# A change to a kernel

A Trainium2 kernel in raw Bass. Each change is traced through the code before it is run; then its result is given, and at the end why.

## The inputs

The reference program's inputs, by name, type and shape:

~~~text
x: float32 [16, 128, 128]
ctx_1024: float32 [16, 77, 128]
mask_1x1xSxS_ik0: int32 [1, 1, 128, 128]
L0_xattn_sa_qw: float32 [128, 128]
L0_xattn_sa_qb: float32 [128]
L0_xattn_sa_kw: float32 [128, 128]
L0_xattn_sa_kb: float32 [128]
L0_xattn_sa_vw: float32 [128, 128]
L0_xattn_sa_vb: float32 [128]
L0_xattn_sa_ow: float32 [128, 128]
L0_xattn_sa_ob: float32 [128]
L0_xattn_ca_qw: float32 [128, 128]
L0_xattn_ca_qb: float32 [128]
L0_xattn_ca_kw: float32 [128, 128]
L0_xattn_ca_kb: float32 [128]
L0_xattn_ca_vw: float32 [128, 128]
L0_xattn_ca_vb: float32 [128]
L0_xattn_ca_ow: float32 [128, 128]
L0_xattn_ca_ob: float32 [128]
L0_xattn_w1: float32 [128, 512]
L0_xattn_b1: float32 [512]
L0_xattn_w2: float32 [512, 128]
L0_xattn_b2: float32 [128]
L0_xattn_g1: float32 [128]
L0_xattn_be1: float32 [128]
L0_xattn_g2: float32 [128]
L0_xattn_be2: float32 [128]
L0_xattn_g3: float32 [128]
L0_xattn_be3: float32 [128]
L1_xattn_gamma: float32 [128]
L1_xattn_beta: float32 [128]
~~~

## The kernel

This version passes the check below. Parts that the changes do not touch are left out, as marked.

~~~python
from contextlib import ExitStack
import concourse.bass as bass
from concourse import mybir
F32 = mybir.dt.float32
BF16 = mybir.dt.bfloat16
I32 = mybir.dt.int32
ALU = mybir.AluOpType
ACT = mybir.ActivationFunctionType
AX_X = mybir.AxisListType.X
AX_XY = mybir.AxisListType.XY
P = 128
NH = 16
HD = 8
UNITS = 4
RH = 4
RG = 2
JJ = 2
HALVES = 2
RP = P // RG
G = 2
MASKED = -float(2 ** 48)
LN_EPS = 1e-5
DEN_EPS = 1e-6
VW = 32
C_SQB, C_SKB, C_CQB, C_CKB, C_B1, C_G1, C_E1, C_G2, C_E2, C_G3, C_E3 = 0, 1, 2, 3, 4, 8, 9, 10, 11, 12, 13
C_SVB, C_CVB = 14, 15
N_COLS = 16
R_SOB, R_COB, R_B2, R_G1, R_E1, R_G2, R_E2, R_G3, R_E3, R_GAM, R_BET = range(11)
N_ROWS = 11
W_SQ, W_SK, W_SV, W_CK, W_SO, W_CO, W_CQ, W_CV, W_1, W_2 = 0, 1, 2, 3, 4, 5, 6, 7, 8, 12
N_W = 16
def decoder_layer_kernel(nc, x, x_t, ctx_n, ctx_t, mask_q, mask_k, weights, cols, rows, ident, out):
    B, S, D = x.shape
    SK = ctx_n.shape[1]
    NG = B // G
    NF = 4
    SCALE = 1.0 / float(HD) ** 0.5
    KLEN = {"s": S, "c": SK}
    CT = 4
    K_COPIES = {"s": 2, "c": 3}
    NEXT, SELF, CROSS, TAIL, LAST = -1, 0, 1, 2, 3
    def static(i):
        return isinstance(i, int)
    def on(i, first):
        return 0 <= i - first < NG if static(i) else True
    def begun(i, first):
        return min(max(i - first, 0), NG) if static(i) else i - first
# ... lines 48 to 51 left out
    JOB_STAGES = [SELF, SELF, CROSS, CROSS]
    def job_index(i, k):
        return count(i, JOB_STAGES, k)
    def schedule(i, k):
        def job(at, back=0):
            if at >= 4:
                return job(at - 4, back - 1)
            if at < 0:
                return job(at + 4, back + 1)
            first = JOB_STAGES[at]
            if not on(i - back, first):
                return None
            return ("s" if first == SELF else "c", at % 2, i - back - first, job_index(i - back, at))
        return job(k), job(k + 1), job(k - 1), job(k - 2)
    PROJ_USES = [
        ("yc0", TAIL, 0, 0), ("cv", CROSS, 0, 1), ("sqk", NEXT, 0, 2),
        ("yc1", TAIL, 1, 0), ("h01", TAIL, 1, 1), ("h23", TAIL, 1, 2), ("ff", TAIL, 1, 4),
        ("ys0", SELF, 2, 0), ("kv", TAIL, 2, 1), ("svck", NEXT, 2, 2), ("yt", TAIL, 2, 4),
        ("ys1", SELF, 3, 0), ("cq", SELF, 3, 2), ("la", TAIL, 3, 2)]
    USE_NAMES = [name for name, *_ in PROJ_USES]
    def bank_of(name):
        return USE_NAMES.index(name) % 2
    def use_index(i, name):
        bank = bank_of(name)
        return count(i, [stage for _, stage, *_ in PROJ_USES[bank::2]], USE_NAMES[bank::2].index(name))
    def uses_at(i, k, u):
        return [name for name, stage, *at in PROJ_USES if tuple(at) == (k, u) and on(i, stage)]
    def wait_reuse(eng, sem, value):
        if not static(value) or value > 0:
            eng.wait_ge(sem, value)
    def run_iterations(iteration):
        for i in range(NEXT, NG + LAST):
            iteration(i)
    with ExitStack() as ctx:
        def sb(name, shape, dt=F32):
            return ctx.enter_context(nc.sbuf_tensor(name, shape, dt))
        def psum(name, shape, dt=F32):
            return ctx.enter_context(nc.psum_tensor(name, shape, dt))
        def sem(name):
            return ctx.enter_context(nc.semaphore(name))
# ... lines 92 to 107 left out
        out_bias = sb("out_bias", [P, 2, P])
        x_all = sb("x_all", [P, B, D])
        r0 = sb("r0", [P, B, D])
# ... lines 111 to 118 left out
        for kind in "sc":
# ... lines 120 to 132 left out
        rden = sb("rden", [P, 2, NH])
# ... lines 134 to 163 left out
        var_l = sb("var_l", [P, G])
        rstd_l = sb("rstd_l", [P, G])
        y4 = sb("y4", [P, G, D])
        y4_g = sb("y4_g", [P, G, D])
        s1_ps = [psum(f"s1_ps{n}", [P, RH * S]) for n in range(2)]
        s2_ps = [psum(f"s2_ps{n}", [P, RH * S]) for n in range(2)]
        av_ps = psum("av_ps", [P, 2 * S])
        post_ps = psum("post_ps", [P, 4, S])
        proj_ps = [psum(f"proj_ps{n}", [P, RH * S]) for n in range(2)]
        names = """w_first w_second w_rest cols_in rows_in ident_in mask_in xall_in xt_loaded0 xt_loaded1 ct_loaded0 ct_loaded1 ct_loaded2 ct_loaded3 cn_loaded
            stored
            id_set bias_set masks_set unit_set zeros_set wide_clear half_set r0_ready resb_set vb_ready fold_ready fold_read
            s1_ready max_done nm_hi nm_ready nmt_ready maxt_ready s2_ready exp_done av_ready av_copied
            pvt_ready rden_ready att_ready attt_ps attt_ready o_ready xpost_ready st_ready mv_ready var_ready
            rstd_ready yn_ready yg_ready res_ready
            proj_full0 proj_read0 proj_full1 proj_read1
            hi_sqk hi_cq hi_ck spread_sq spread_sk spread_cq spread_ck
            st3_ready mv3_ready var3_ready rstd3_ready y3_ready y3g_ready r3_ready
            relq_ready expq_ready phiq_ready relk_ready expk_ready phik_ready
            den_ready rec4_ready st4_ready mv4_ready var4_ready rstd4_ready y4_ready y4g_ready out_ready"""
        M = {n: sem(n) for n in names.split()}
        nmt_ps = post_ps[:, 2, 0:S // 2].bitcast(BF16)
        def wait_full(eng, i, name):
            eng.wait_ge(M[f"proj_full{bank_of(name)}"], use_index(i, name) + 1)
        def wait_read(eng, i, name):
            eng.wait_ge(M[f"proj_read{bank_of(name)}"], use_index(i, name) + 1)
        def full(name):
            return M[f"proj_full{bank_of(name)}"]
        def read(name):
            return M[f"proj_read{bank_of(name)}"]
        def wait_spread(eng, key, g):
            eng.wait_ge(M["spread_" + key], 16 * (4 * JJ if key[1] == "q" else 4) * (g + 1))
        def part_of(key, s):
            return (lo if (s // 2 if key[1] == "q" else s % 2) else hi)[key]
        def s2_done(eng, kind, g):
            if g >= 0:
                eng.wait_ge(M["s2_ready"], UNITS * (job_index(g, 2) if kind == "s" else job_index(g + 1, 4)))
        def spread_k(eng, kind, g):
            if kind == "s":
# ... lines 203 to 211 left out
        def _(sp):
            def load_xt(g):
                sp.dma_start(xt_in[:, g % 2, :, :], x_t[bass.ds(g, 1)].rearrange("a p b n -> (a p) b n")).then_inc(
                    M[f"xt_loaded{g % 2}"], 16)
            def spread_q(i, name, kind, g):
                wait_read(sp, i, name)
                if g < 2:
                    sp.wait_ge(M["wide_clear"], 1 if kind == "s" else 2)
                s2_done(sp, kind, g - 2)
                for s in range(4):
# ... lines 222 to 226 left out
            def load_ct(g):
                sp.dma_start(ct_in[:, g % CT, :, :], ctx_t[bass.ds(g, 1)].rearrange("a p b n -> (a p) b n")).then_inc(
                    M[f"ct_loaded{g % CT}"], 16)
            def settle():
                sp.nop(nofuse=True)
            load_xt(0)
            sp.dma_start(w_sb[:, 0:2, :], weights[:, 0:2, :]).then_inc(M["w_first"], 16)
            sp.dma_start(mask_q_i[:], mask_q).then_inc(M["mask_in"], 16)
            sp.dma_start(w_sb[:, 2:6, :], weights[:, 2:6, :]).then_inc(M["w_second"], 16)
            load_ct(0)
            def late_loads():
                load_xt(1)
                load_ct(1)
                sp.dma_start(row_sb[:], rows.unsqueeze(0).to_broadcast([P, N_ROWS, P])).then_inc(M["rows_in"], 16)
                sp.dma_start(x_all[:], x.rearrange("b p d -> p b d")).then_inc(M["xall_in"], 16)
                sp.dma_start(w_sb[:, 6:N_W, :], weights[:, 6:N_W, :]).then_inc(M["w_rest"], 16)
            def iteration(i):
                if i > NEXT and on(i + 1, NEXT):
                    wait_full(sp, i - 1, "svck")
                    settle()
                    load_xt(i - NEXT + 1)
                    if i + 2 >= CT:
                        wait_full(sp, i - 1, "cv")
                        settle()
                    load_ct(i - NEXT + 1)
                if on(i, TAIL):
                    wait_reuse(sp, M["phik_ready"], i - TAIL)
                    settle()
                    if not static(i) or i > TAIL:
                        wait_read(sp, i - 1, "kv")
                    settle()
                    sp.dma_start(cn_in[:, :, 0:D], ctx_n[bass.ds((i - TAIL) * G, G)].rearrange(
                        "b k d -> k b d")).then_inc(M["cn_loaded"], 16)
                if on(i, NEXT):
                    spread_q(i, "sqk", "s", i - NEXT)
                    if i > NEXT:
                        spread_k(sp, "s", i - NEXT)
                    else:
                        late_loads()
                if on(i, LAST):
                    g = i - LAST
                    sp.wait_ge(M["out_ready"], g + 1)
                    settle()
                    sp.dma_start(out[bass.ds(g * G, G)].rearrange("b p d -> p b d"),
                                 o_all[:, bass.ds(g * G, G), :]).then_inc(M["stored"], 16)
                if on(i, NEXT):
                    wait_read(sp, i, "svck")
                    spread_k(sp, "c", i - NEXT)
                if on(i, SELF):
                    spread_q(i, "cq", "c", i - SELF)
            run_iterations(iteration)
            sp.wait_ge(M["stored"], 16 * NG)
        @block.tensor
        def _(pe):
            pe.wait_ge(M["w_first"], 16)
            def query_major(kind, b, g, job, h):
                n = KLEN[kind]
                if h == 0:
                    wait_spread(pe, kind + "q", g)
                    wait_spread(pe, kind + "k", g)
                wait_reuse(pe, M["max_done"], job * UNITS + RG * h)
                if kind == "s":
                    for r in range(RG):
                        nc.tensor.matmul(s1_ps[r][:, :], id_b[:], bias_q[:].unsqueeze(1).to_broadcast([P, RH, n]),
                                         start=True, stop=False, skip_group_check=True)
                for uu in range(2):
                    u = 2 * h + uu
                    for jj in range(JJ):
                        for r in range(RG):
                            rows = slice(RP * r, RP * (r + 1))
                            at = (uu * JJ + jj) * n
                            last = nc.tensor.matmul(s1_ps[r][:, at:at + n], wide[kind][rows, g % 2, jj, u, b, :],
                                                    rows_k[kind][rows, g % K_COPIES[kind], u, b, :],
                                                    start=(kind == "c"), stop=True, skip_group_check=True)
                            if uu == 1 and jj == JJ - 1:
                                last.then_inc(M["s1_ready"], 1)
            def transpose_max(job):
                pe.wait_ge(M["nm_ready"], job + 1)
                wait_reuse(pe, M["maxt_ready"], job)
                wait_reuse(pe, M["xpost_ready"], job - 2)
                nc.tensor.transpose(nmt_ps, nm_parts[:], id_b[:]).then_inc(M["nmt_ready"], 1)
            def key_major(kind, b, g, job, h):
                n = KLEN[kind]
                wait_reuse(pe, M["exp_done"], job * UNITS + RG * h)
                if kind == "s":
                    for r in range(RG):
                        nc.tensor.matmul(s2_ps[r][:, :], id_b[:], bias_k[:].unsqueeze(1).to_broadcast([P, RH, S]),
                                         start=True, stop=False, skip_group_check=True)
                for uu in range(2):
                    u = 2 * h + uu
                    for r in range(RG):
                        rows = slice(RP * r, RP * (r + 1))
                        nc.tensor.matmul(s2_ps[r][0:n, uu * JJ * S:(uu + 1) * JJ * S],
                                         rows_k[kind][rows, g % K_COPIES[kind], u, b, :],
                                         wide[kind][rows, g % 2, :, u, b, :],
                                         start=(kind == "c" and uu == 0), stop=False, skip_group_check=True)
                if h == 0:
                    pe.wait_ge(M["maxt_ready"], job + 1)
                for uu in range(2):
                    u = 2 * h + uu
                    for r in range(RG):
                        rows = slice(RP * r, RP * (r + 1))
                        last = nc.tensor.matmul(s2_ps[r][0:n, uu * JJ * S:(uu + 1) * JJ * S],
                                                unit_sel[rows, u, 0:n], max_x[rows, b, :, :],
                                                start=False, stop=True, skip_group_check=True)
                        if uu == 1:
                            last.then_inc(M["s2_ready"], 1)
            def times_v(i, kind, b, g, job, half):
                if half == 0:
                    if job == 0:
                        pe.wait_ge(M["fold_read"], 1)
                    wait_reuse(pe, M["av_copied"], job)
                    if b == 0:
                        wait_read(pe, i if kind == "c" else i - 1, "cv" if kind == "c" else "svck")
                pe.wait_ge(M["exp_done"], job * UNITS + RG * (half + 1))
                for u in (2 * half, 2 * half + 1):
                    a, rr = u // 2, u % 2
                    for r in range(RH):
                        last = nc.tensor.matmul(av_ps[32 * r:32 * r + VW, rr * S:(rr + 1) * S],
                                                v_aug[kind][:, b, u, r, :],
                                                probs[0:KLEN[kind], half, r // JJ, rr, r % JJ, :],
                                                start=(u == 0), stop=(a == 1), skip_group_check=True)
                last.then_inc(M["av_ready"], 1)
            def post_transpose_pv(kind, b, g, job):
                pe.wait_ge(M["av_copied"], job + 1)
                wait_reuse(pe, M["xpost_ready"], job)
                for rr in range(2):
                    last = nc.tensor.transpose(post_ps[:, rr, :], av_sb[:, b, rr * S:(rr + 1) * S], id_f[:])
                last.then_inc(M["pvt_ready"], 1)
            def post_transpose_att(kind, b, g, job):
                pe.wait_ge(M["att_ready"], job + 1)
                nc.tensor.transpose(post_ps[:, 2, :], att[:, b, :], id_f[:]).then_inc(M["attt_ps"], 1)
            def post_project(kind, b, g, job):
                pe.wait_ge(M["attt_ready"], job + 1)
                nc.tensor.matmul(post_ps[:, 3, :], att_t[:, b, :], w_sb[:, W_SO if kind == "s" else W_CO, :],
                                 start=True, stop=True).then_inc(M["o_ready"], 1)
# ... lines 363 to 420 left out
            def light_work(i, k, u):
                prev_y = schedule(i, k)[3]
                for name in uses_at(i, k, u):
                    if name[0] == "y" and name != "yt":
                        transpose_y(i, name, prev_y[3])
                    elif name == "cv":
                        project_v(open_bank(i, "cv"), W_CV, ct_in[:, (i - CROSS) % CT, :, :], SK).then_inc(full("cv"), 1)
                    elif name == "svck":
                        g = i - NEXT
                        if static(i) and i == NEXT:
                            pe.wait_ge(M["w_second"], 16)
                        pe.wait_ge(M[f"ct_loaded{g % CT}"], 16 * (g // CT + 1))
                        bank = open_bank(i, "svck")
                        project_v(bank, W_SV, xt_in[:, g % 2, :, :], S)
                        project_t(bank, W_CK, ct_in[:, g % CT, :, :], G * S, G * SK).then_inc(full("svck"), 1)
                        if static(i) and i == NEXT:
                            fold_value_bias()
                    elif name == "sqk":
                        pe.wait_ge(M[f"xt_loaded{(i - NEXT) % 2}"], 16 * ((i - NEXT) // 2 + 1))
                        project_qk(i, "sqk", W_SQ, W_SK, xt_in[:, (i - NEXT) % 2, :, :], S)
                    elif name == "cq":
                        wait_read(pe, i, "ys0")
                        wait_read(pe, i, "ys1")
                        project_t(open_bank(i, "cq"), W_CQ, x1_t[:], 0, G * S).then_inc(full("cq"), 1)
                    elif name == "h01":
                        wait_read(pe, i, "yc0")
                        wait_read(pe, i, "yc1")
                        mlp_up(i, "h01", 0)
                    elif name == "h23":
                        mlp_up(i, "h23", 2)
                    elif name == "ff":
                        mlp_down(i)
                    elif name == "kv":
                        context_kv(i)
                    elif name == "yt":
                        transpose_y3(i)
                    elif name == "la":
                        linear_attention(i)
            def iteration(i):
                if static(i) and i == SELF:
                    pe.wait_ge(M["w_rest"], 16)
                for k in range(4):
                    cur, nxt, prev, _ = schedule(i, k)
                    if static(i) and i == NEXT and k == 3:
                        pe.wait_ge(M["bias_set"], 1)
                        pe.wait_ge(M["unit_set"], 1)
                    if nxt:
                        query_major(*nxt, 0)
                    if prev:
                        times_v(i, *prev, 1)
                    light_work(i, k, 0)
                    if cur:
                        key_major(*cur, 0)
                    if prev:
                        post_transpose_pv(*prev)
                    light_work(i, k, 1)
                    if nxt:
                        query_major(*nxt, 1)
                    if cur:
                        key_major(*cur, 1)
                    if prev:
                        post_transpose_att(*prev)
                    light_work(i, k, 2)
                    if cur:
                        times_v(i, *cur, 0)
                    if prev:
                        post_project(*prev)
                    if nxt:
                        transpose_max(nxt[3])
                    light_work(i, k, 3)
                    light_work(i, k, 4)
            run_iterations(iteration)
        @block.scalar
        def _(act):
            act.dma_start(id_f[:], ident).then_inc(M["ident_in"], 16)
            act.dma_start(col_sb[:], cols).then_inc(M["cols_in"], 16)
            act.dma_start(mask_k_i[:], mask_k).then_inc(M["mask_in"], 16)
            act.wait_ge(M["half_set"], 1)
            nc.scalar.activation(warm[:], neg_half[:], ACT.Exp)
            act.wait_ge(M["cols_in"], 16)
            def col(c):
                return col_sb[:, c:c + 1]
            def exp_bank(kind, b, g, job, h, r):
                n = KLEN[kind]
                act.wait_ge(M["s2_ready"], job * UNITS + RG * h + r + 1)
                if not static(job) or job > 0:
                    act.wait_ge(M["av_ready"], 2 * (job - 1) + h + 1)
                nc.scalar.activation(probs[0:n, h, r, :, :, :].rearrange("p u j n -> p (u j n)"), s2_ps[r][0:n, :],
                                     ACT.Exp, scale=SCALE).then_inc(M["exp_done"], 1)
            def copy_av(kind, b, g, job):
                act.wait_ge(M["av_ready"], (job + 1) * 2)
                wait_reuse(act, M["pvt_ready"], job - 1)
                nc.scalar.copy(av_sb[:, b, :], av_ps[:, :]).then_inc(M["av_copied"], 1)
            def copy_att(kind, b, g, job):
                act.wait_ge(M["attt_ps"], job + 1)
                wait_reuse(act, M["o_ready"], job - 1)
                nc.scalar.copy(att_t[:, b, :], post_ps[:, 2, :]).then_inc(M["attt_ready"], 1)
            def scale_y(i, name):
                kind, b = name[1], int(name[2])
# ... lines 520 to 523 left out
                if name == "yc0" and (not static(i) or i > TAIL):
                    wait_full(act, i - 1, "h23")
                nc.scalar.activation(dst[:, b, :], proj_ps[bank_of(name)][:, 0:S], ACT.Identity, bias=col(bias),
                                     scale=col(gain)).then_inc(read(name), 1)
# ... lines 528 to 534 left out
            def store_v(i, name, kind):
                n = KLEN[kind]
                wait_full(act, i, name)
                wait_reuse(act, M["av_ready"], 2 * job_index(i, 2 if kind == "s" else 0))
                src = proj_ps[bank_of(name)][0:n, 0:G * D].rearrange("k (b a h d) -> k a b h d", b=G, a=2, d=HD)
                for a in range(2):
# ... lines 541 to 544 left out
            def relu(i, name, c):
                wait_full(act, i, name)
                if c == 0 and (not static(i) or i > TAIL):
                    wait_full(act, i - 1, "ff")
                for h in range(2):
                    last = nc.scalar.activation(
                        hid[:, c + h, :, :],
                        proj_ps[bank_of(name)][:, h * G * S:(h + 1) * G * S].rearrange("p (b n) -> p b n", b=G),
                        ACT.Relu, bias=col(C_B1 + c + h))
                last.then_inc(read(name), 1)
            def light_work(i, k, u):
                if (k, u) == (1, 0) and on(i, TAIL):
                    act.wait_ge(M["cn_loaded"], 16 * (i - TAIL + 1))
                    wait_reuse(act, M["phik_ready"], i - TAIL)
                    nc.scalar.activation(e_k[:], cn_in[:, :, 0:D], ACT.Relu, scale=-1.0).then_inc(M["relk_ready"], 1)
                    act.wait_ge(M["relk_ready"], i - TAIL + 1)
                    nc.scalar.activation(e_k[:], e_k[:], ACT.Exp, scale=-1.0).then_inc(M["expk_ready"], 1)
                for name in uses_at(i, k, u):
                    bank = proj_ps[bank_of(name)]
                    if name[0] == "y" and name != "yt":
                        scale_y(i, name)
                    elif name == "sqk":
                        wait_full(act, i, "sqk")
                        split_hi(i, "sqk", i - NEXT, "sq", 0, C_SQB)
                        split_hi(i, "sqk", i - NEXT, "sk", G * S, C_SKB).then_inc(M["hi_sqk"], 1)
                        if i == NEXT:
                            wait_read(act, i, "sqk")
                            spread_k(act, "s", 0)
                    elif name == "cv":
                        store_v(i, "cv", "c").then_inc(read("cv"), 1)
                    elif name == "svck":
                        store_v(i, "svck", "s")
                        split_hi(i, "svck", i - NEXT, "ck", G * S, C_CKB).then_inc(M["hi_ck"], 1)
                    elif name == "cq":
                        wait_full(act, i, "cq")
                        split_hi(i, "cq", i - SELF, "cq", 0, C_CQB).then_inc(M["hi_cq"], 1)
                    elif name == "h01":
                        relu(i, name, 0)
                    elif name == "h23":
                        relu(i, name, 2)
                    elif name == "kv":
                        wait_full(act, i, "kv")
                        if not static(i) or i > TAIL:
                            wait_full(act, i - 1, "la")
                        nc.scalar.copy(kv_sb[:], bank[:, 0:G * (D + 1)].rearrange("p (b n) -> p b n", b=G)).then_inc(
                            read("kv"), 1)
                    elif name == "yt":
                        wait_full(act, i, "yt")
                        wait_reuse(act, M["phiq_ready"], i - TAIL)
                        nc.scalar.activation(x3_t[:], bank[:, 0:G * S].rearrange("p (b n) -> p b n", b=G),
                                             ACT.Identity, bias=col(C_E3), scale=col(C_G3)).then_inc(read("yt"), 1)
                        wait_read(act, i, "yt")
                        nc.scalar.activation(e_q[:], x3_t[:], ACT.Relu, scale=-1.0).then_inc(M["relq_ready"], 1)
                        act.wait_ge(M["relq_ready"], i - TAIL + 1)
                        nc.scalar.activation(e_q[:], e_q[:], ACT.Exp, scale=-1.0).then_inc(M["expq_ready"], 1)
            def iteration(i):
                for k in range(4):
                    cur, _, prev, _ = schedule(i, k)
                    if prev:
                        copy_av(*prev)
                    light_work(i, k, 0)
                    if cur:
                        exp_bank(*cur, 0, 0)
                        exp_bank(*cur, 0, 1)
                    light_work(i, k, 1)
                    if cur:
                        exp_bank(*cur, 1, 0)
                    if prev:
                        copy_att(*prev)
                    if cur:
                        exp_bank(*cur, 1, 1)
                    light_work(i, k, 2)
                    light_work(i, k, 4)
            run_iterations(iteration)
        @block.vector
        def _(dve):
            nc.vector.memset(nm_parts[:], 0.0)
            for kind in "sc":
                nc.vector.memset(v_aug[kind][:], 0.0)
            nc.vector.memset(cn_in[:, :, D:D + 1], 1.0).then_inc(M["zeros_set"], 1)
            dve.wait_ge(M["zeros_set"], 1)
            for kind in "sc":
                for a in range(2):
                    nc.vector.memset(v_aug[kind][:, :, 2 * a:2 * a + 2, :, 9 * a + HD:9 * a + HD + 1], 1.0)
            dve.wait_ge(M["ident_in"], 16)
            nc.vector.tensor_copy(id_b[:], id_f[:]).then_inc(M["id_set"], 1)
            dve.wait_ge(M["id_set"], 1)
            by_head = id_f[:].rearrange("p (x u j) -> p x u j", u=UNITS, j=JJ)
            nc.vector.tensor_reduce(max_is_j[:], by_head.rearrange("p x u j -> p j x u"), AX_XY, ALU.add)
            nc.vector.tensor_reduce(max_is_u[:], by_head.rearrange("p x u j -> p u x j"), AX_XY, ALU.add).then_inc(
                M["masks_set"], 1)
            dve.wait_ge(M["masks_set"], 1)
            nc.vector.tensor_copy(unit_sel[:], max_is_u[:].unsqueeze(2).to_broadcast([P, UNITS, P])).then_inc(
                M["unit_set"], 1)
            dve.wait_ge(M["cols_in"], 16)
            nc.vector.tensor_copy(vb_wide[:], col_sb[:, C_SVB:C_SVB + 2].unsqueeze(2).to_broadcast([P, 2, P])).then_inc(
                M["vb_ready"], 1)
            dve.wait_ge(M["mask_in"], 32)
            nc.vector.tensor_scalar(bias_k[:], mask_k_i[:], 0.0, MASKED, ALU.is_equal, ALU.mult)
            nc.vector.tensor_scalar(bias_q[:], mask_q_i[:], 0.0, MASKED, ALU.is_equal, ALU.mult).then_inc(
                M["bias_set"], 1)
            def col(c):
                return col_sb[:, c:c + 1]
            def max_bank(kind, b, g, job, h, r):
                n = KLEN[kind]
                dve.wait_ge(M["s1_ready"], job * UNITS + RG * h + r + 1)
                scores = s1_ps[r][:, 0:RH * n].rearrange("p (j n) -> p j n", j=RH)
                nc.vector.tensor_reduce(neg_max[:, b, r, RH * h:RH * (h + 1)], scores, AX_X, ALU.max,
                                        negate=True).then_inc(M["max_done"], 1)
            def split_max(kind, b, g, job):
                dve.wait_ge(M["max_done"], (job + 1) * UNITS)
                wait_reuse(dve, M["nmt_ready"], job)
                parts = nm_parts[:].rearrange("p (r x) -> p r x", r=RG)
                nc.vector.tensor_copy(parts[:, :, 0:NH // RG], neg_max[:, b, :, :]).then_inc(M["nm_hi"], 1)
                dve.wait_ge(M["nm_hi"], job + 1)
                nc.vector.tensor_tensor(parts[:, :, NH // RG:2 * NH // RG], neg_max[:, b, :, :],
                                        parts[:, :, 0:NH // RG], ALU.subtract).then_inc(M["nm_ready"], 1)
            def widen_max(kind, b, g, job):
                dve.wait_ge(M["nmt_ready"], job + 1)
                wait_reuse(dve, M["s2_ready"], (job - 1) * UNITS)
                nc.vector.tensor_tensor(max_x[:, b, :, :], nmt_ps.unsqueeze(1).to_broadcast([P, JJ, S]),
                                        max_is_j[:].unsqueeze(2).to_broadcast([P, JJ, S]), ALU.mult).then_inc(
                    M["maxt_ready"], 1)
            def normalise(kind, b, g, job):
                pv = post_ps[:, 0:2, :].rearrange("q rr (r w) -> q (rr r) w", w=VW)[:, :, 0:2 * (HD + 1)].rearrange(
                    "q h (a w) -> q h a w", a=2)
                rd = rden[:, b, :].rearrange("q (h a) -> q h a", a=2)
                dve.wait_ge(M["pvt_ready"], job + 1)
                nc.vector.reciprocal(rd, pv[:, :, :, HD]).then_inc(M["rden_ready"], 1)
                dve.wait_ge(M["rden_ready"], job + 1)
                wait_reuse(dve, M["attt_ps"], job - 1)
                nc.vector.tensor_tensor(att[:, b, :].rearrange("q (a h d) -> q h a d", a=2, d=HD), pv[:, :, :, 0:HD],
                                        rd.unsqueeze(3).to_broadcast([P, 2 * RH, 2, HD]), ALU.mult).then_inc(
                    M["att_ready"], 1)
            def residual(kind, b, g, job):
                res = r0 if kind == "s" else r1
                dve.wait_ge(M["o_ready"], job + 1)
                if kind == "c":
                    dve.wait_ge(M["res_ready"], job - 3)
                nc.vector.tensor_tensor(x_post[:, b, :].unsqueeze(1), post_ps[:, 3, :].unsqueeze(1),
                                        res[:, bass.ds(g * G + b, 1), :], ALU.add).then_inc(M["xpost_ready"], 1)
            def statistics(kind, b, g, job):
                dve.wait_ge(M["xpost_ready"], job + 1)
                nc.vector.bn_stats(st6[:, b, :], x_post[:, b, :]).then_inc(M["st_ready"], 1)
                dve.wait_ge(M["st_ready"], job + 1)
                dve.nop(nofuse=True)
                nc.vector.bn_aggr(mv[:, b, :], st6[:, b, :]).then_inc(M["mv_ready"], 1)
            def standardise(kind, b, g, job):
                dve.wait_ge(M["rstd_ready"], job + 1)
                wait_reuse(dve, M["yg_ready"], job - 1)
                nc.vector.tensor_scalar(y_n[:, b, :], x_post[:, b, :], mv[:, b, 0:1], rstd[:, b, :], ALU.subtract,
                                        ALU.mult).then_inc(M["yn_ready"], 1)
            def split_lo(i, name, key, at, c):
                n = lo[key].shape[2]
                return nc.vector.scalar_tensor_tensor(
                    lo[key][:], proj_ps[bank_of(name)][:, at:at + G * n].rearrange("p (b n) -> p b n", b=G),
                    col(c), hi[key][:], ALU.add, ALU.subtract)
            def norm_stats(src, st, mom, names, g):
                s_st, s_mv = names
                for b in range(G):
                    last = nc.vector.bn_stats(st[:, b, :], src[:, b, :])
                last.then_inc(M[s_st], 1)
                dve.wait_ge(M[s_st], g + 1)
                dve.nop(nofuse=True)
                for b in range(G):
                    last = nc.vector.bn_aggr(mom[:, b, :], st[:, b, :])
                last.then_inc(M[s_mv], 1)
            def fold_out_bias():
                dve.wait_ge(M["rows_in"], 16)
                dve.wait_ge(M["fold_ready"], 1)
                for n, r in ((0, R_SOB), (1, R_COB)):
                    last = nc.vector.tensor_tensor(out_bias[:, n, :], av_ps[:, n * P:(n + 1) * P], row_sb[:, r, :],
                                                   ALU.add)
                last.then_inc(M["fold_read"], 1)
            def light_work(i, k, u):
                g = i - TAIL
                if (k, u) == (0, 0) and on(i, LAST):
                    wait_read(dve, i - 1, "la")
                    norm_stats(x4, st6_l, mv_l, ("st4_ready", "mv4_ready"), i - LAST)
                if (k, u) == (0, 4) and on(i, NEXT):
                    dve.wait_ge(M["hi_sqk"], i - NEXT + 1)
                    split_lo(i, "sqk", "sq", 0, C_SQB)
                    split_lo(i, "sqk", "sk", G * S, C_SKB).then_inc(read("sqk"), 1)
                if (k, u) == (1, 1) and on(i, TAIL):
                    dve.wait_ge(M["expk_ready"], g + 1)
                    nc.vector.scalar_tensor_tensor(phi_k[:], e_k[:], 1.0, cn_in[:, :, 0:D], ALU.subtract,
                                                   ALU.max).then_inc(M["phik_ready"], 1)
                if (k, u) == (2, 0) and on(i, TAIL):
                    wait_full(dve, i, "ff")
                    dve.wait_ge(M["res_ready"], job_index(i, 0))
                    nc.vector.tensor_tensor(x3[:], proj_ps[bank_of("ff")][:, 0:G * D].rearrange("p (b d) -> p b d", b=G),
                                            r2[:, bass.ds(g * G, G), :], ALU.add).then_inc(read("ff"), 1)
                if (k, u) == (2, 1) and on(i, TAIL):
                    wait_read(dve, i, "ff")
                    norm_stats(x3, st6_f, mv_f, ("st3_ready", "mv3_ready"), g)
                if (k, u) == (2, 3) and on(i, TAIL):
                    dve.wait_ge(M["rstd3_ready"], g + 1)
                    wait_reuse(dve, M["y3g_ready"], g)
                    for b in range(G):
                        last = nc.vector.tensor_scalar(y3[:, b, :], x3[:, b, :], mv_f[:, b, 0:1], rstd_f[:, b:b + 1],
                                                       ALU.subtract, ALU.mult)
                    last.then_inc(M["y3_ready"], 1)
                if (k, u) == (2, 4) and on(i, NEXT):
                    dve.wait_ge(M["hi_ck"], i - NEXT + 1)
                    split_lo(i, "svck", "ck", G * S, C_CKB).then_inc(read("svck"), 1)
                    if static(i) and i == NEXT:
                        fold_out_bias()
                if (k, u) == (3, 1) and on(i, TAIL):
                    dve.wait_ge(M["expq_ready"], g + 1)
                    nc.vector.scalar_tensor_tensor(phi_q[:], e_q[:], 1.0, x3_t[:], ALU.subtract, ALU.max).then_inc(
                        M["phiq_ready"], 1)
                if (k, u) == (3, 3) and on(i, SELF):
                    dve.wait_ge(M["hi_cq"], i - SELF + 1)
                    split_lo(i, "cq", "cq", 0, C_CQB).then_inc(read("cq"), 1)
                if (k, u) == (3, 4) and on(i, TAIL):
                    wait_full(dve, i, "la")
                    la = proj_ps[bank_of("la")][:, 0:G * (D + 1)].rearrange("p (b n) -> p b n", b=G)
                    nc.vector.tensor_scalar(den[:], la[:, :, D], DEN_EPS, None, ALU.add).then_inc(M["den_ready"], 1)
                    dve.wait_ge(M["den_ready"], g + 1)
                    nc.vector.reciprocal(rec4[:], den[:]).then_inc(M["rec4_ready"], 1)
                    dve.wait_ge(M["rec4_ready"], g + 1)
                    dve.wait_ge(M["r3_ready"], g + 1)
                    wait_reuse(dve, M["y4_ready"], g)
                    for b in range(G):
                        last = nc.vector.scalar_tensor_tensor(x4[:, b, :].unsqueeze(1), la[:, b:b + 1, 0:D],
                                                              rec4[:, b:b + 1], r3[:, bass.ds(g * G + b, 1), :],
                                                              ALU.mult, ALU.add)
                    last.then_inc(read("la"), 1)
            def iteration(i):
                if static(i) and i == SELF:
                    dve.wait_ge(M["r0_ready"], 1)
                for k in range(4):
                    cur, nxt, prev, prev_y = schedule(i, k)
                    if nxt:
                        max_bank(*nxt, 0, 0)
                        max_bank(*nxt, 0, 1)
                    light_work(i, k, 0)
                    if prev:
                        normalise(*prev)
                    light_work(i, k, 1)
                    if nxt:
                        max_bank(*nxt, 1, 0)
                        max_bank(*nxt, 1, 1)
                        split_max(*nxt)
                    light_work(i, k, 2)
                    if nxt:
                        widen_max(*nxt)
                    if prev:
                        residual(*prev)
                        statistics(*prev)
                    light_work(i, k, 3)
                    if prev:
                        standardise(*prev)
                    light_work(i, k, 4)
            run_iterations(iteration)
        @block.gpsimd
        def _(pool):
            nc.gpsimd.memset(neg_half[:], -0.5).then_inc(M["half_set"], 1)
            for kind in "sc":
                nc.gpsimd.memset(wide[kind][:].rearrange("p a j u b n -> p (a j u b n)").bitcast(F32), 0.0).then_inc(
                    M["wide_clear"], 1)
            pool.wait_ge(M["half_set"], 1)
            pool.wait_ge(M["rows_in"], 16)
            pool.wait_ge(M["xall_in"], 16)
            def row(r, n):
                return row_sb[:, r:r + 1, :].to_broadcast([P, n, P])
            pool.wait_ge(M["fold_read"], 1)
            nc.gpsimd.tensor_tensor(r0[:], x_all[:], out_bias[:, 0:1, :].to_broadcast([P, B, P]), ALU.add).then_inc(
                M["r0_ready"], 1)
            nc.gpsimd.tensor_tensor(res_bias[:, 0, :], row_sb[:, R_E1, :], out_bias[:, 1, :], ALU.add)
            nc.gpsimd.tensor_tensor(res_bias[:, 1, :], row_sb[:, R_E2, :], row_sb[:, R_B2, :], ALU.add).then_inc(
                M["resb_set"], 1)
            pool.wait_ge(M["resb_set"], 1)
            def inverse_root(kind, b, g, job):
                pool.wait_ge(M["mv_ready"], job + 1)
                nc.gpsimd.tensor_scalar(var_e[:, b, :], mv[:, b, 1:2], LN_EPS, None, ALU.add).then_inc(M["var_ready"], 1)
                pool.wait_ge(M["var_ready"], job + 1)
                nc.gpsimd.tensor_tensor(rstd[:, b, :], var_e[:, b, :], neg_half[:, 0:1], ALU.pow).then_inc(
                    M["rstd_ready"], 1)
            def next_residual(kind, b, g, job):
                gain, n, res = (R_G1, 0, r1) if kind == "s" else (R_G2, 1, r2)
                pool.wait_ge(M["yn_ready"], job + 1)
                nc.gpsimd.tensor_tensor(y_g[:], y_n[:, b, :], row_sb[:, gain, :], ALU.mult).then_inc(M["yg_ready"], 1)
                pool.wait_ge(M["yg_ready"], job + 1)
                nc.gpsimd.tensor_tensor(res[:, bass.ds(g * G + b, 1), :], y_g[:].unsqueeze(1),
                                        res_bias[:, n:n + 1, :], ALU.add).then_inc(M["res_ready"], 1)
            def last_norm(g):
                pool.wait_ge(M["mv4_ready"], g + 1)
                nc.gpsimd.tensor_scalar(var_l[:], mv_l[:, :, 1], LN_EPS, None, ALU.add).then_inc(M["var4_ready"], 1)
                pool.wait_ge(M["var4_ready"], g + 1)
                nc.gpsimd.tensor_tensor(rstd_l[:], var_l[:], neg_half[:], ALU.pow).then_inc(M["rstd4_ready"], 1)
                pool.wait_ge(M["rstd4_ready"], g + 1)
                for b in range(G):
                    last = nc.gpsimd.tensor_scalar(y4[:, b, :], x4[:, b, :], mv_l[:, b, 0:1], rstd_l[:, b:b + 1],
                                                   ALU.subtract, ALU.mult)
                last.then_inc(M["y4_ready"], 1)
                pool.wait_ge(M["y4_ready"], g + 1)
                nc.gpsimd.tensor_tensor(y4_g[:], y4[:], row(R_GAM, G), ALU.mult).then_inc(M["y4g_ready"], 1)
                pool.wait_ge(M["y4g_ready"], g + 1)
                nc.gpsimd.tensor_tensor(o_all[:, bass.ds(g * G, G), :], y4_g[:], row(R_BET, G), ALU.add).then_inc(
                    M["out_ready"], 1)
            def iteration(i):
                g = i - TAIL
                for k in range(4):
                    cur, nxt, prev, prev_y = schedule(i, k)
                    if k == 0 and on(i, LAST):
                        last_norm(i - LAST)
                    if k == 2 and on(i, TAIL):
                        pool.wait_ge(M["mv3_ready"], g + 1)
                        nc.gpsimd.tensor_scalar(var_f[:], mv_f[:, :, 1], LN_EPS, None, ALU.add).then_inc(
                            M["var3_ready"], 1)
                        pool.wait_ge(M["var3_ready"], g + 1)
                        nc.gpsimd.tensor_tensor(rstd_f[:], var_f[:], neg_half[:], ALU.pow).then_inc(
                            M["rstd3_ready"], 1)
                    if prev:
                        inverse_root(*prev)
                        next_residual(*prev)
                    if k == 2 and on(i, TAIL):
                        pool.wait_ge(M["y3_ready"], g + 1)
                        nc.gpsimd.tensor_tensor(y3_g[:], y3[:], row(R_G3, G), ALU.mult).then_inc(M["y3g_ready"], 1)
                        pool.wait_ge(M["y3g_ready"], g + 1)
                        nc.gpsimd.tensor_tensor(r3[:, bass.ds(g * G, G), :], y3_g[:], row(R_E3, G), ALU.add).then_inc(
                            M["r3_ready"], 1)
            run_iterations(iteration)
def kernel(**inputs):
# ... lines 870 to 903 left out
    args = [nc.dram_tensor("in_" + n, v.shape, mybir.dt.from_np(v.dtype), kind="ExternalInput").ap()
            for n, v in data.items()]
    out = nc.dram_tensor("out", (b, s, d), F32, kind="ExternalOutput").ap()
# ... lines 907 to 910 left out
~~~

## The check

Each version is built for the chip and then run in the instruction-level simulator with its race detector on. The run must end, and the outputs must be finite and agree with the reference within bounds. A version can fail by a data race, a semaphore race, a deadlock, NaN or inf, wrong values, a read of memory that it has not written, or a refusal by the build. The simulator fills memory that was never written with NaN and refuses most reads of bytes that still belong to an earlier tile. The race detector takes semaphore waits and drains, with what follows from them, as order. Queue order serves between TensorE's matmuls and transposes, except in the row-tile case below; on another engine it does not order a compute instruction's write after an earlier compute instruction's read, whatever the distance. It also counts as data races, when nothing orders them, two engines on one PSUM bank and 32-partition quadrant, reads included; two matmuls from different row tiles of one tiling mode into one bank and quadrant; and two Pool instructions in which different Q7 cores both read or both write the same 16 partitions, the cores being counted from each operand's start partition. A wait on an engine's compute instruction covers its earlier compute instructions. Most reads of SBUF or PSUM bytes last written under another tensor's name are refused, padding included.

## Change 1, to the kernel above

~~~diff
--- before.py
+++ after.py
@@ -65,7 +65,7 @@
         return job(k), job(k + 1), job(k - 1), job(k - 2)
     PROJ_USES = [
         ("yc0", TAIL, 0, 0), ("cv", CROSS, 0, 1), ("sqk", NEXT, 0, 2),
-        ("yc1", TAIL, 1, 0), ("h01", TAIL, 1, 1), ("h23", TAIL, 1, 2), ("ff", TAIL, 1, 4),
+        ("yc1", TAIL, 1, 0), ("h01", TAIL, 1, 2), ("h23", TAIL, 1, 3), ("ff", TAIL, 1, 4),
         ("ys0", SELF, 2, 0), ("kv", TAIL, 2, 1), ("svck", NEXT, 2, 2), ("yt", TAIL, 2, 4),
         ("ys1", SELF, 3, 0), ("cq", SELF, 3, 2), ("la", TAIL, 3, 2)]
     USE_NAMES = [name for name, *_ in PROJ_USES]
@@ -167,10 +167,11 @@
         y4_g = sb("y4_g", [P, G, D])
         s1_ps = [psum(f"s1_ps{n}", [P, RH * S]) for n in range(2)]
         s2_ps = [psum(f"s2_ps{n}", [P, RH * S]) for n in range(2)]
-        av_ps = psum("av_ps", [P, 2 * S])
+        av_bank = psum("av_bank", [P, 4 * S])
+        av_ps = av_bank[:, 0:2 * S]
         post_ps = psum("post_ps", [P, 4, S])
         proj_ps = [psum(f"proj_ps{n}", [P, RH * S]) for n in range(2)]
-        names = """w_first w_second w_rest cols_in rows_in ident_in mask_in xall_in xt_loaded0 xt_loaded1 ct_loaded0 ct_loaded1 ct_loaded2 ct_loaded3 cn_loaded
+        names = """w_first w_second w_rest cols_in rows_in ident_in mask_in x_loaded0 x_loaded1 xt_loaded0 xt_loaded1 ct_loaded0 ct_loaded1 ct_loaded2 ct_loaded3 cn_loaded
             stored
             id_set bias_set masks_set unit_set zeros_set wide_clear half_set r0_ready resb_set vb_ready fold_ready fold_read
             s1_ready max_done nm_hi nm_ready nmt_ready maxt_ready s2_ready exp_done av_ready av_copied
@@ -182,7 +183,7 @@
             relq_ready expq_ready phiq_ready relk_ready expk_ready phik_ready
             den_ready rec4_ready st4_ready mv4_ready var4_ready rstd4_ready y4_ready y4g_ready out_ready"""
         M = {n: sem(n) for n in names.split()}
-        nmt_ps = post_ps[:, 2, 0:S // 2].bitcast(BF16)
+        nmt_ps = av_bank[:, 2 * S:2 * S + S // 2].bitcast(BF16)
         def wait_full(eng, i, name):
             eng.wait_ge(M[f"proj_full{bank_of(name)}"], use_index(i, name) + 1)
         def wait_read(eng, i, name):
@@ -234,11 +235,14 @@
             sp.dma_start(mask_q_i[:], mask_q).then_inc(M["mask_in"], 16)
             sp.dma_start(w_sb[:, 2:6, :], weights[:, 2:6, :]).then_inc(M["w_second"], 16)
             load_ct(0)
+            def load_x(g):
+                sp.dma_start(x_all[:, bass.ds(g * G, G), :], x[bass.ds(g * G, G)].rearrange("b p d -> p b d")).then_inc(
+                    M[f"x_loaded{g % 2}"], 16)
             def late_loads():
                 load_xt(1)
                 load_ct(1)
                 sp.dma_start(row_sb[:], rows.unsqueeze(0).to_broadcast([P, N_ROWS, P])).then_inc(M["rows_in"], 16)
-                sp.dma_start(x_all[:], x.rearrange("b p d -> p b d")).then_inc(M["xall_in"], 16)
+                load_x(0)
                 sp.dma_start(w_sb[:, 6:N_W, :], weights[:, 6:N_W, :]).then_inc(M["w_rest"], 16)
             def iteration(i):
                 if i > NEXT and on(i + 1, NEXT):
@@ -249,6 +253,10 @@
                         wait_full(sp, i - 1, "cv")
                         settle()
                     load_ct(i - NEXT + 1)
+                if on(i + 1, SELF) and i + 1 > SELF:
+                    wait_reuse(sp, M["r0_ready"], i)
+                    settle()
+                    load_x(i + 1)
                 if on(i, TAIL):
                     wait_reuse(sp, M["phik_ready"], i - TAIL)
                     settle()
@@ -303,7 +311,6 @@
             def transpose_max(job):
                 pe.wait_ge(M["nm_ready"], job + 1)
                 wait_reuse(pe, M["maxt_ready"], job)
-                wait_reuse(pe, M["xpost_ready"], job - 2)
                 nc.tensor.transpose(nmt_ps, nm_parts[:], id_b[:]).then_inc(M["nmt_ready"], 1)
             def key_major(kind, b, g, job, h):
                 n = KLEN[kind]
@@ -331,7 +338,9 @@
                                                 start=False, stop=True, skip_group_check=True)
                         if uu == 1:
                             last.then_inc(M["s2_ready"], 1)
-            def times_v(i, kind, b, g, job, half):
+            def times_v(i, kind, b, g, job, half, masked=None):
+                if masked:
+                    pe.wait_ge(M["maxt_ready"], masked[3] + 1)
                 if half == 0:
                     if job == 0:
                         pe.wait_ge(M["fold_read"], 1)
@@ -467,24 +476,24 @@
                     if nxt:
                         query_major(*nxt, 0)
                     if prev:
-                        times_v(i, *prev, 1)
-                    light_work(i, k, 0)
+                        times_v(i, *prev, 1, cur)
                     if cur:
                         key_major(*cur, 0)
+                    light_work(i, k, 0)
                     if prev:
                         post_transpose_pv(*prev)
                     light_work(i, k, 1)
                     if nxt:
                         query_major(*nxt, 1)
+                    if prev:
+                        post_transpose_att(*prev)
                     if cur:
                         key_major(*cur, 1)
                     if prev:
-                        post_transpose_att(*prev)
+                        post_project(*prev)
                     light_work(i, k, 2)
                     if cur:
                         times_v(i, *cur, 0)
-                    if prev:
-                        post_project(*prev)
                     if nxt:
                         transpose_max(nxt[3])
                     light_work(i, k, 3)
@@ -553,7 +562,7 @@
                         ACT.Relu, bias=col(C_B1 + c + h))
                 last.then_inc(read(name), 1)
             def light_work(i, k, u):
-                if (k, u) == (1, 0) and on(i, TAIL):
+                if (k, u) == (0, 4) and on(i, TAIL):
                     act.wait_ge(M["cn_loaded"], 16 * (i - TAIL + 1))
                     wait_reuse(act, M["phik_ready"], i - TAIL)
                     nc.scalar.activation(e_k[:], cn_in[:, :, 0:D], ACT.Relu, scale=-1.0).then_inc(M["relk_ready"], 1)
@@ -602,18 +611,19 @@
                     cur, _, prev, _ = schedule(i, k)
                     if prev:
                         copy_av(*prev)
+                    if cur:
+                        exp_bank(*cur, 0, 0)
                     light_work(i, k, 0)
                     if cur:
-                        exp_bank(*cur, 0, 0)
                         exp_bank(*cur, 0, 1)
                     light_work(i, k, 1)
-                    if cur:
-                        exp_bank(*cur, 1, 0)
                     if prev:
                         copy_att(*prev)
                     if cur:
+                        exp_bank(*cur, 1, 0)
                         exp_bank(*cur, 1, 1)
                     light_work(i, k, 2)
+                    light_work(i, k, 3)
                     light_work(i, k, 4)
             run_iterations(iteration)
         @block.vector
@@ -681,6 +691,8 @@
                 dve.wait_ge(M["o_ready"], job + 1)
                 if kind == "c":
                     dve.wait_ge(M["res_ready"], job - 3)
+                else:
+                    dve.wait_ge(M["r0_ready"], g + 1)
                 nc.vector.tensor_tensor(x_post[:, b, :].unsqueeze(1), post_ps[:, 3, :].unsqueeze(1),
                                         res[:, bass.ds(g * G + b, 1), :], ALU.add).then_inc(M["xpost_ready"], 1)
             def statistics(kind, b, g, job):
@@ -737,7 +749,7 @@
                 if (k, u) == (2, 1) and on(i, TAIL):
                     wait_read(dve, i, "ff")
                     norm_stats(x3, st6_f, mv_f, ("st3_ready", "mv3_ready"), g)
-                if (k, u) == (2, 3) and on(i, TAIL):
+                if (k, u) == (2, 2) and on(i, TAIL):
                     dve.wait_ge(M["rstd3_ready"], g + 1)
                     wait_reuse(dve, M["y3g_ready"], g)
                     for b in range(G):
@@ -747,8 +759,6 @@
                 if (k, u) == (2, 4) and on(i, NEXT):
                     dve.wait_ge(M["hi_ck"], i - NEXT + 1)
                     split_lo(i, "svck", "ck", G * S, C_CKB).then_inc(read("svck"), 1)
-                    if static(i) and i == NEXT:
-                        fold_out_bias()
                 if (k, u) == (3, 1) and on(i, TAIL):
                     dve.wait_ge(M["expq_ready"], g + 1)
                     nc.vector.scalar_tensor_tensor(phi_q[:], e_q[:], 1.0, x3_t[:], ALU.subtract, ALU.max).then_inc(
@@ -771,13 +781,13 @@
                                                               ALU.mult, ALU.add)
                     last.then_inc(read("la"), 1)
             def iteration(i):
-                if static(i) and i == SELF:
-                    dve.wait_ge(M["r0_ready"], 1)
                 for k in range(4):
                     cur, nxt, prev, prev_y = schedule(i, k)
                     if nxt:
                         max_bank(*nxt, 0, 0)
                         max_bank(*nxt, 0, 1)
+                    if prev_y:
+                        standardise(*prev_y)
                     light_work(i, k, 0)
                     if prev:
                         normalise(*prev)
@@ -786,16 +796,17 @@
                         max_bank(*nxt, 1, 0)
                         max_bank(*nxt, 1, 1)
                         split_max(*nxt)
+                    if prev:
+                        residual(*prev)
                     light_work(i, k, 2)
+                    if prev:
+                        statistics(*prev)
                     if nxt:
                         widen_max(*nxt)
-                    if prev:
-                        residual(*prev)
-                        statistics(*prev)
                     light_work(i, k, 3)
-                    if prev:
-                        standardise(*prev)
                     light_work(i, k, 4)
+                if static(i) and i == NEXT:
+                    fold_out_bias()
             run_iterations(iteration)
         @block.gpsimd
         def _(pool):
@@ -805,16 +816,17 @@
                     M["wide_clear"], 1)
             pool.wait_ge(M["half_set"], 1)
             pool.wait_ge(M["rows_in"], 16)
-            pool.wait_ge(M["xall_in"], 16)
             def row(r, n):
                 return row_sb[:, r:r + 1, :].to_broadcast([P, n, P])
             pool.wait_ge(M["fold_read"], 1)
-            nc.gpsimd.tensor_tensor(r0[:], x_all[:], out_bias[:, 0:1, :].to_broadcast([P, B, P]), ALU.add).then_inc(
-                M["r0_ready"], 1)
             nc.gpsimd.tensor_tensor(res_bias[:, 0, :], row_sb[:, R_E1, :], out_bias[:, 1, :], ALU.add)
             nc.gpsimd.tensor_tensor(res_bias[:, 1, :], row_sb[:, R_E2, :], row_sb[:, R_B2, :], ALU.add).then_inc(
                 M["resb_set"], 1)
             pool.wait_ge(M["resb_set"], 1)
+            def first_residual(g):
+                pool.wait_ge(M[f"x_loaded{g % 2}"], 16 * (g // 2 + 1))
+                nc.gpsimd.tensor_tensor(r0[:, bass.ds(g * G, G), :], x_all[:, bass.ds(g * G, G), :],
+                                        out_bias[:, 0:1, :].to_broadcast([P, G, P]), ALU.add).then_inc(M["r0_ready"], 1)
             def inverse_root(kind, b, g, job):
                 pool.wait_ge(M["mv_ready"], job + 1)
                 nc.gpsimd.tensor_scalar(var_e[:, b, :], mv[:, b, 1:2], LN_EPS, None, ALU.add).then_inc(M["var_ready"], 1)
@@ -847,6 +859,8 @@
                 g = i - TAIL
                 for k in range(4):
                     cur, nxt, prev, prev_y = schedule(i, k)
+                    if k == 0 and on(i, SELF):
+                        first_residual(i - SELF)
                     if k == 0 and on(i, LAST):
                         last_norm(i - LAST)
                     if k == 2 and on(i, TAIL):
~~~

### Trace

1. Hunks in order.
 - PROJ_USES: h01 goes from (1,1) to (1,2), h23 from (1,2) to (1,3); list order and bank parity stay.
 - `av_ps` becomes columns 0:2S of a new one-bank `av_bank`.
 - Semaphores: `xall_in` becomes `x_loaded0/1`.
 - `nmt_ps` moves from post_ps to `av_bank[:, 2*S:...]`.
 - SP: x loads per group through `load_x`, with a reuse wait on `r0_ready`.
 - `transpose_max`: the `xpost_ready` wait goes.
 - `times_v`: gains a `masked` wait on `maxt_ready`.
 - PE order: key_major(0) before light work 0; post_transpose_att before key_major(1); post_project before light work 2.
 - ACT: the e_k work goes to (0,4), the exp order changes, and a u=3 light-work call is added.
 - DVE: r0_ready wait per group, y3 at (2,2), fold_out_bias at the end of iteration NEXT, standardise one slot later, residual and statistics earlier.
 - Pool: r0 is computed per group by `first_residual`.

2. x and r0. `load_x(0)` runs in late_loads. In iteration i = 0..NG-2, SP waits `r0_ready` >= i and loads group i+1. Group g+2 reuses semaphore g%2 at i = g+1, after r0_ready g+1, that is, after first_residual(g), which itself waited on x_loaded. No increment can therefore meet the wrong wait. first_residual uses out_bias after `fold_read`. DVE's residual "s" waits `dve.wait_ge(M["r0_ready"], g + 1)` and reads only that group. Closed.

3. standardise moved by a slot. Does Pool hang? `next_residual(prev)` now waits for a yn_ready that comes at the next DVE slot's start, after max_bank(nxt,0). That max needs only query_major(nxt,0), the first PE work of that slot. For the k=2 tail, Pool finishes the k=1 prev from DVE's standardise at k=2, which precedes norm_stats at (2,1); Pool then supplies rstd3 for DVE's (2,2). No cycle shows. x_post[:, b] is next written by job+2 at slot job+3, and standardise runs at slot job+2, so order holds; residual and standardise share DVE, and statistics and Pool waits lie between.

4. Light work. ACT dispatches u=3 through `light_work(i, k, 3)`, so h23 is read there; PE calls u=3 too. PE h01 waits for the yc0 and yc1 reads, made by ACT at (0,0) and (1,0). open_bank, mlp_up and mlp_down are partly left out, but index order within each bank is unchanged. e_k at (0,4) still waits `cn_loaded` and `phik_ready`.

5. post_ps. PE writes pv after `av_copied` and xpost_ready job; DVE normalise reads after pvt_ready; PE writes att^T after att_ready; ACT copies; post_project waits attt_ready; DVE residual waits o_ready. Each engine hand-over in that bank has its wait, and the nmt traffic has left it. The removed `xpost_ready` wait protected only that old bank.

6. Collisions in av_bank, which now holds av (PE write, ACT read) and nmt (PE write, DVE read).
 - DVE's widen_max(nxt) against PE's next times_v(prev,1): `pe.wait_ge(M["maxt_ready"], masked[3] + 1)` orders it, since the next slot's cur is that nxt. times_v(cur,0) comes after it in queue.
 - ACT's copy_av(prev) against transpose_max(nxt): post_transpose_pv(prev) waits `av_copied` earlier in the same slot, so it is ordered even where cur is None (i=0, k=3).
 - copy_av against widen_max: copy_av follows av_ready, given after the maxt wait; the next widen_max follows nmt_ready, given after av_copied.
 - Startup: DVE runs widen_max(0), after nmt_ready, and then fold_out_bias; times_v(job 0) waits `fold_read`, and transpose_max(1) waits nm_ready 2, which DVE gives after fold_out_bias. Bytes of av in 0:2S survive transpose_max(0), which writes other columns.
 No collision is found.

7. Space and legality: av_bank is [128, 4*S] fp32 with S=128, 2048 bytes, one bank. av_ps had half of it, and the bank was otherwise idle. nmt's 256 bytes sit at byte 1024 of the bank and start on a word with even length, so each bf16 pair is an aligned word.

8. Written bits in av_bank: is an accumulation open while the transpose runs? times_v has `start=(u == 0)`. Half 0 issues u=0 (columns 0:S) and u=1 (columns S:2S); half 1 issues u=2 and u=3 on the same columns without start, to add. PE order in a slot is times_v(cur, 0), then `transpose_max(nxt[3])`, and only in the next slot times_v(prev, 1). So the transpose of nxt falls between the two halves of cur.

9. What that transpose does to the bits. The Trainium skill's PSUM page says a PE transpose of 1- or 2-byte elements clears the bank's bits as a first_mm matmul does, whatever its flag, over the whole 2 KiB bank in the quadrants written, and that it sets none of its own. `nmt_ps` is BF16 on all 128 partitions, so all four quadrants lose the bits of columns 0:2S. The data stays but is no longer added to.

10. First trip: i=0, k=0, cur is job 0 and nxt is job 1. times_v(job 0, half 0) writes av with bits set; transpose_max(1) clears them. At k=1, times_v(job 0, half 1) has start False with clear bits: u=2 and u=3 overwrite. At i=0, k=1, nxt is None (CROSS starts at 1), so job 1 survives; a middle trip with every slot filled breaks each job.

11. What the overwrite leaves. v_aug is memset to 0.0; the ones are at `2 * a:2 * a + 2, :, 9 * a + HD`. For u=2,3 (a=1) the one is at column 17, and column 8 got 0.0. store_v is partly left out; it takes a loop over a and d of width HD, and the reader's layout (HD+1 columns per a) puts a=1 values at 9..16. So half 1 gives exactly 0 on column 8, where half 0 had put the a=0 denominator. Before the change the sum there was 0 + denominator; now it is 0.

12. Follow it: copy_av, the pv transpose, then `nc.vector.reciprocal(rd, pv[:, :, :, HD])` divides by 0 for a=0, giving inf. The following multiply takes pv values of a=0, also overwritten with zero products, times inf, which is NaN. It goes through att, post_project and residual to the outputs.

13. Weighing. No race, hang or build refusal was found; the waits for the shared bank are complete. The clear of accumulation bits comes with job 0 on every schedule, because PE queue order fixes it. Lost partial sums alone would be finite wrong values, but the lost part includes the softmax denominator, so the first visible failure should be inf, then NaN. The forecast is E, with F as the nearest alternative if the hidden store_v lines put something nonzero in column 8.

Verdict before the run: it produces NaN or inf (chance of passing: 8 in 100).

### Result

The version produced NaN or inf.

~~~text
NonfiniteError: rden has 8192 nonfinite elements, 50%
~~~

## Trying a fix

Steps 8 to 12 found it: `rden` is nonfinite in 8192 elements, 50%, matching the a=0 denominators of step 11. `nmt_ps` in `av_bank` set it off. The repair needs an exact transposition that preserves the bits of 0:2S; an fp32-output matmul without start does, and keeps the PE order.

~~~diff
--- before.py
+++ after.py
@@ -184,5 +184,5 @@
             den_ready rec4_ready st4_ready mv4_ready var4_ready rstd4_ready y4_ready y4g_ready out_ready"""
         M = {n: sem(n) for n in names.split()}
-        nmt_ps = av_bank[:, 2 * S:2 * S + S // 2].bitcast(BF16)
+        nmt_ps = av_bank[:, 2 * S:3 * S]
         def wait_full(eng, i, name):
             eng.wait_ge(M[f"proj_full{bank_of(name)}"], use_index(i, name) + 1)
@@ -312,5 +312,6 @@
                 pe.wait_ge(M["nm_ready"], job + 1)
                 wait_reuse(pe, M["maxt_ready"], job)
-                nc.tensor.transpose(nmt_ps, nm_parts[:], id_b[:]).then_inc(M["nmt_ready"], 1)
+                nc.tensor.matmul(nmt_ps, nm_parts[:], id_b[:], start=(job == 0), stop=True,
+                                 skip_group_check=True).then_inc(M["nmt_ready"], 1)
             def key_major(kind, b, g, job, h):
                 n = KLEN[kind]
~~~

Before each `transpose_max` after job 0, `times_v` half 0 has cleared the bits of columns 2S:3S, so the matmul overwrites there and leaves the sums of 0:2S open. Job 0 uses start, when none is open. Identity products of bf16 values are exact in fp32, and the bank still holds 4*S columns. Residual risks are mixed operand types in `widen_max`, whose declarations are left out, and a fault that the NaN hid; both look small. Chance of passing: 88 in 100.

The patched version passed the check.

The pass confirms that the fault is gone from the simulated kernel; the patched version was not run on a chip. The patch cures it and adds no wait. It gives up the BF16 output: 512 bytes per partition instead of 256. `start=(job == 0)` was not tested alone, and "when none is open" leans on the left-out `fold_value_bias`. The repair does not strictly need a transposition that preserves the bits: `transpose_max` could instead come before `times_v(i, *cur, 0)`, with the `maxt_ready` wait moved there. That order was not run. One correction: "`rden` is nonfinite in 8192 elements" cannot count the tensor, whose `[P, 2, NH]` is 4096; the broadcast `rd` has 16384.

## Why change 1 failed

The rule is the one on the Trainium skill's PSUM page: a PE transpose of 1- or 2-byte elements clears the `has_written` bits of its whole bank in the quadrants it writes, and sets none of its own. In the first kernel `nmt_ps` lay in `post_ps`, where no accumulation stays open. A chip would be harmed: the clearing is measured on trn2.

The trace in hindsight. The forecast was right. Steps 8 to 11 decided it.

Step 6 is false in one detail: it says `post_transpose_pv(prev)` waits "earlier in the same slot, so it is ordered even where cur is None (i=0, k=3)". At i=0, k=3, prev is `job(2)`, a CROSS job, so it is None too; the `av_copied` wait for job 1 was met at k=2. The order still holds by PE's queue. The step also says that `times_v(cur,0)` comes after the masked `times_v(prev,1)` in the queue. Where prev is None and cur is not, as at i=1, k=0, there is no such call; the `maxt_ready` wait in `key_major` orders it there.

Steps 11 and 12 lean on left-out `store_v`; the nonfinite `rden` supports the zero denominator. Step 7 takes S=128, which the printed lines imply but do not state.

To carry over. When a PE transpose of 1- or 2-byte elements shares a PSUM bank and a 32-partition quadrant with a matmul accumulation, check PE issue order for a transpose between the `start` matmul and the last adding one; disjoint columns and complete waits do not protect the bits.
